# A change to a kernel

A Trainium2 kernel in raw Bass. Each change is traced through the code before it is run; then its result is given, and at the end why.

## The inputs

The reference program's inputs, by name, type and shape:

~~~text
x: float32 [128, 32, 512]
itok_B_78_3631: int32 [128]
itok_B_0_15: int32 [128]
itok_B_2_6: int32 [128]
L0_cond_log_dt: float32 [32]
L0_cond_C: float32 [32, 64, 2]
L0_cond_log_A_real: float32 [32, 64]
L0_cond_A_imag: float32 [32, 64]
L0_cond_D: float32 [32]
L1_cond_weights: float32 [16, 32, 32]
L2_cond_weights: float32 [16, 32, 32]
L3_cond_W_gate: float32 [1376, 512]
L3_cond_W_up: float32 [1376, 512]
L3_cond_W_down: float32 [512, 1376]
L3_cond_A_gate: float32 [1, 16, 16, 512]
L3_cond_B_gate: float32 [1, 16, 1376, 16]
L3_cond_A_up: float32 [1, 16, 16, 512]
L3_cond_B_up: float32 [1, 16, 1376, 16]
L3_cond_A_down: float32 [1, 16, 16, 1376]
L3_cond_B_down: float32 [1, 16, 512, 16]
~~~

## The kernel

This version passes the check below. Parts that the changes do not touch are left out, as marked.

~~~python
import math
from contextlib import ExitStack
import concourse.bass as bass
from concourse import mybir
ALU = mybir.AluOpType
ACT = mybir.ActivationFunctionType
F32 = mybir.dt.float32
F32R = mybir.dt.float32r
I32 = mybir.dt.int32
SP, ACTE = mybir.EngineType.SP, mybir.EngineType.Activation
B, C, T = 128, 32, 512
NS = 64
NCOND = 16
F = 1376
NA, RANK = 16, 16
P = 128
KT = T // P
FT = -(-F // P)
FTAIL = F - (FT - 1) * P
FP = FT * P
UI, UN = 32, T // 32
GB = P // C
NG = 2
BB = NG * GB
TB = BB * C
NBLK = B // BB
WGU = 2 * KT * FP
WCOLS = WGU + FT * T
NWC = 8
WC = WCOLS // NWC
NW0 = 2
NWP = 5
BJ = 2
BCH = [list(range(j, min(j + BJ, FT))) for j in range(0, FT, BJ)]
WA, WAD, WB, WBD = RANK * 2 * KT, RANK * FT, FT * 2 * P, T
XJ = (4, 7)
WBDJ = {1: (0, 1), 2: (2, 3), 3: (4, 5), 4: (6, 7)}
AGJ = {6: (0, 1, 2), 7: (3, 4, 5), 8: (6, 7)}
AGSJ = 9
BDJ = 5
CHJ = {2 * c - 1: c for c in range(2, len(BCH))}
MIXJ = (6, 9)
RESJ = 1
ROUND = 12582912.0
PIC = 3.1415925
C1 = 6.28125
C2 = 2.0 * math.pi - C1
K_ID, K_BLK = 0, 128
K_N = 384
K_T, K_PU, K_PV, K_S = 0, 512, 528, 560
K_PN = 568
UCOLS, VCOLS = C * UN, C * UI
X_SB = UCOLS
X_SBH = UCOLS + C
X_COS = UCOLS + 2 * C
X_CB = X_COS + UCOLS
X_V = X_CB + C
X_N = X_V + VCOLS
def cond_resid_kernel(nc, xT, x, lens, idx, ssm, dskip, cst, cstp, w1t, w2, wall, ta, tad, tb, tbd, out):
    kpad = nc.dram_tensor("kpad", (C, P + T), F32, kind="Internal").ap()
    x1p = nc.dram_tensor("x1p", (B * C, T), F32, kind="Internal").ap()
    tm_d = nc.dram_tensor("tm_d", (NCOND, C, 2, C), F32, kind="Internal").ap()
    x1p_bct = x1p.rearrange("(b c) t -> b c t", c=C)
    ctx = ExitStack()
    with ctx:
        def sem(name):
            return ctx.enter_context(nc.semaphore(name))
        def sbin(stack):
            return lambda name, shape, dt=F32: stack.enter_context(nc.sbuf_tensor(name, shape, dt))
        ps = ctx.enter_context(nc.psum_tensor("ps", [P, 8, 512], F32))
# ... lines 71 to 73 left out
        la = ps[:, 6, :]
# ... lines 75 to 77 left out
        wmp = ps[0:C, 5, :]
        def split_buffers(name, shape):
            hi = sbin(ctx)(name + "_hi", shape, F32R)
            with ExitStack() as raw_only:
                raw = sbin(raw_only)(name + "_raw", shape)
            return hi, raw, sbin(ctx)(name + "_lo", shape, F32R)
        sb = sbin(ctx)
        cs = sb("cs", [P, K_N])
# ... lines 86 to 88 left out
        w_hi, w_raw, w_lo = split_buffers("w", [P, WCOLS])
# ... lines 90 to 96 left out
        xs = sb("xs", [P, X_N])
        kk = sb("kk", [P, X_N])
        ex = sb("ex", [P, UCOLS + VCOLS])
        sm = sb("sm", [P, 24, C])
        zer = sb("zer", [C, P])
        kf = sb("kf", [UN, C, UI])
        wms = sb("wms", [C, NCOND, 2, C])
        w1s = sb("w1s", [C, NCOND, C])
        w2s = sb("w2s", [C, NCOND, C])
        prep.close()
        sb = sbin(conv)
        us = [sb("us_hi", [P, 4, KT * B], F32R), sb("us_lo", [P, 4, KT * B], F32R)]
# ... lines 109 to 111 left out
        ur = sb("ur", [P, 4, KT * B])
# ... lines 113 to 118 left out
        x1s = [sb("x1_hi", [P, T], F32R), sb("x1_lo", [P, T], F32R)]
        x3n = sb("x3n", [P, NG, T])
        xres = sb("xres", [P, NG, T])
        x3s = [sb("x3_hi", [P, KT, TB], F32R), sb("x3_lo", [P, KT, TB], F32R)]
        tsb = sb("tsb", [P, 2, TB])
        th = [sb("t_hi", [P, 2, TB], F32R), sb("t_lo", [P, 2, TB], F32R)]
# ... lines 125 to 129 left out
        io = sb("io", [P, 2, T])
        wbd = sb("wbd", [P, NG, 2, P], F32R)
        names = """pk cst small lens w12 zer kf kst kout wm wms tst u0 u1 tt0 tt1
            a1 dch ph ex tg kuv kps uhi thi usp0 usp1 usp2 usp3 tsp0 tsp1 tsp2 tsp3 whi wlo y0 y1 y2 y3
            ev0 ev1 ev2 ev3 yst0 yst1 done ag aghi aglo adg adhi adlo b0 b1 bhi blo bdg bdhi bdlo wbd
            xin xsum x1hi x1lo x3mm x3n x3t res x3hi x3lo la tm th tl gu silu mul ahi alo down
            tdone tdm tdth tdtl accd evac ost wz""".split() + [f"wl{n}" for n in range(NWC)]
        s = {n: sem("s_" + n) for n in names}
        def at(eng, value):
            return value if isinstance(value, int) else eng.snap(value)
# ... lines 140 to 144 left out
        def load_toeplitz(eng, h, p):
            src = kpad[bass.ds(h, 2), 0:T] if not isinstance(h, int) else kpad[h:h + 2, 0:T]
            src = bass.AP(src.tensor, src.offset, [[1, P], [P + T, 2], [1, T]])
            eng.dma_start(tr[:, 2 * p:2 * p + 2, :], src).then_inc(s[f"tt{p}"], 16)
        def rows_of(b):
            return b // GB, (b % GB) * C, (b % GB + 1) * C
        def entries(engine, i, which, count):
            row = ixs[0:1, bass.ds((i * 2 + which) * BB, BB)]
            _, values = nc.values_load_multi_w_load_instructions(row, engines=(engine,), min_val=0, max_val=count - 1)
            return [bass.ds(v, 1) for v in values]
        def load_ag(eng, e, batches):
            for b in batches:
                eng.dma_start(ag_raw[:, b * WA:(b + 1) * WA], ta[e[b]].rearrange("a p w -> (a p) w")
                              ).then_inc(s["ag"], 16)
        def load_wbd(eng, e, batches):
            for b in batches:
                g, p0, p1 = rows_of(b)
                eng.dma_start(wbd[p0:p1, g, :, p0:p1].bitcast(F32), tm_d[e[b]].rearrange("a c l d -> (a c) l d")
                              ).then_inc(s["wbd"], 16)
        def w_cols(n):
            return slice(n * WC, (n + 1) * WC)
        block = ctx.enter_context(nc.Block())
        @block.sync
        def _(sp):
# ... lines 169 to 184 left out
            sp.wait_ge(s["wms"], 2)
            sp.dma_start(tm_d.rearrange("s c l d -> c s l d"), wms[:]).then_inc(s["tst"], 16)
            first_mixes = entries(SP, 0, 1, NCOND)
            sp.wait_ge(s["wz"], 1)
            sp.wait_ge(s["tst"], 16)
            load_wbd(sp, first_mixes, range(BB))
            def conv_io(it, last):
                nxt = [at(sp, it * 4 + 4 + 2 * p) for p in range(2)]
                here = [at(sp, it * 4 + 2 * p) for p in range(2)]
                for p in range(2):
                    if not last:
                        sp.wait_ge(s[f"usp{2 * p}"], it + 1)
                        sp.wait_ge(s[f"usp{2 * p + 1}"], it + 1)
                        sp.dma_start(ur[:, 2 * p:2 * p + 2, :],
                                     xT[bass.ds(nxt[p], 2)].rearrange("c p w -> p c w")).then_inc(s[f"u{p}"], 16)
                        sp.wait_ge(s[f"tsp{2 * p}"], it + 1)
                        sp.wait_ge(s[f"tsp{2 * p + 1}"], it + 1)
                        load_toeplitz(sp, nxt[p], p)
                    sp.wait_ge(s[f"ev{2 * p}"], it + 1)
                    sp.wait_ge(s[f"ev{2 * p + 1}"], it + 1)
                    sp.dma_start(x1p_bct[:, bass.ds(here[p], 2), :], yo[:, 2 * p:2 * p + 2, :]
                                 ).then_inc(s[f"yst{p}"], 16)
            with sp.Fori(0, C // 4 - 1) as it:
                conv_io(it, False)
            conv_io(C // 4 - 1, True)
            sp.wait_ge(s["yst0"], 16 * C // 4)
            sp.wait_ge(s["yst1"], 16 * C // 4)
            sp.dma_start(io[:, 0, :], x1p[0:P, :]).then_inc(s["xin"], 16)
            sp.wait_ge(s["done"], 3)
            def load_adg(e, free):
                if free is not None:
                    sp.wait_ge(*free)
                for b in range(BB):
                    sp.dma_start(adg_raw[:, b * WAD:(b + 1) * WAD], tad[e[b]].rearrange("a p w -> (a p) w")
                                 ).then_inc(s["adg"], 16)
            def load_b(e, c, free):
                if free is not None:
                    sp.wait_ge(*free)
                o, w = BCH[c][0] * 2 * P, len(BCH[c]) * 2 * P
                for b in range(BB):
                    sp.dma_start(bg_raw[b * RANK:(b + 1) * RANK, c % 2, 0:w],
                                 tb[e[b], :, o:o + w].rearrange("a k w -> (a k) w")).then_inc(s[f"b{c % 2}"], 16)
            def load_bdg(e, free):
                if free is not None:
                    sp.wait_ge(*free)
                for b in range(BB):
                    sp.dma_start(bdg_raw[b * RANK:(b + 1) * RANK, :], tbd[e[b]].rearrange("a k w -> (a k) w")).then_inc(s["bdg"], 16)
            def load_x(i, g, stored=None):
                first = at(sp, i * TB + g * P)
                if stored is not None:
                    sp.wait_ge(s["ost"], stored)
                if g > 0:
                    sp.wait_ge(s["x1lo"], i * NG + g)
                sp.dma_start(io[:, 0, :], x1p[bass.ds(first, P), :]).then_inc(s["xin"], 16)
                sp.dma_start(io[:, 1, :], x[bass.ds(first, P), :]).then_inc(s["xin"], 16)
            def store_out(i):
                first = [at(sp, i * TB + g * P) for g in range(NG)]
                for g in range(NG):
                    sp.wait_ge(s["evac"], (i + 1) * NG + g + 1)
                    sp.dma_start(out[bass.ds(first[g], P), :], io[:, g, :]).then_inc(s["ost"], 16)
            def block_io(i, first, last):
                e = entries(SP, i, 0, NA)
                if first:
                    load_x(0, 1)
                load_b(e, 0, None if first else (s["gu"], (i - 1) * FT + BCH[-2][-1] + 1))
                load_b(e, 1, None if first else (s["gu"], i * FT))
                load_adg(e, None if first else (s["tdone"], i))
                load_bdg(e, None if first else (s["accd"], i))
                if not first:
                    store_out(i - 1)
                for c in range(2, len(BCH)):
                    load_b(e, c, (s["gu"], i * FT + BCH[c - 2][-1] + 1))
                    if c < 4 and not last:
                        load_x(i + 1, c - 2, i * 16 * NG if c == 2 and not first else None)
# ... lines 259 to 265 left out
        def _(pool):
            nc.gpsimd.memset(zer[:], 0.0).then_inc(s["zer"], 1)
            nc.gpsimd.memset(wbd[:].bitcast(F32), 0.0).then_inc(s["wz"], 1)
            for n in range(NWP):
                pool.wait_ge(s["whi"], n + 1)
                nc.gpsimd.tensor_tensor(w_lo[:, w_cols(n)], w_raw[:, w_cols(n)],
                                        w_hi[:, w_cols(n)].bitcast(F32), ALU.subtract).then_inc(s["wlo"], 1)
            def lows(it):
                for k in range(4):
                    pool.wait_ge(s["thi"], it * 4 + k + 1)
                    nc.gpsimd.tensor_tensor(ts_[1][:, k, :], tr[:, k, :], ts_[0][:, k, :].bitcast(F32),
                                            ALU.subtract).then_inc(s[f"tsp{k}"], 1)
            with pool.Fori(0, C // 4) as it:
                lows(it)
            for k in range(4):
                pool.wait_ge(s[f"tsp{k}"], C // 4)
            pool.wait_ge(s["yst0"], 16 * C // 4)
            pool.wait_ge(s["yst1"], 16 * C // 4)
            pool.sem_inc(s["done"], 1)
            pool.wait_ge(s["done"], 3)
            def block_sum(i, g):
                pool.wait_ge(s["xin"], (i * NG + g + 1) * 32)
                nc.gpsimd.tensor_tensor(io[:, 0, :], io[:, 0, :], io[:, 1, :], ALU.add).then_inc(s["xsum"], 1)
                pool.wait_ge(s["x1hi"], i * NG + g + 1)
                nc.gpsimd.tensor_tensor(x1s[1][:], io[:, 0, :], x1s[0][:].bitcast(F32),
                                        ALU.subtract).then_inc(s["x1lo"], 1)
            def ag_low(i):
                pool.wait_ge(s["aghi"], i + 1)
                nc.gpsimd.tensor_tensor(ag_lo[:], ag_raw[:], ag_hi[:].bitcast(F32), ALU.subtract
                                        ).then_inc(s["aglo"], 1)
            def bdg_low(i):
                pool.wait_ge(s["bdhi"], i + 1)
                nc.gpsimd.tensor_tensor(bdg_lo[:], bdg_raw[:], bdg_hi[:].bitcast(F32), ALU.subtract
                                        ).then_inc(s["bdlo"], 1)
            block_sum(0, 0)
            block_sum(0, 1)
            ag_low(0)
            def lows3(i, last):
                for j in range(FT):
                    m = P if j < FT - 1 else FTAIL
                    pool.wait_ge(s["ahi"], i * FT + j + 1)
                    nc.gpsimd.tensor_tensor(ac[1][0:m, j % 2, :], sg[0:m, j % 2, :], ac[0][0:m, j % 2, :].bitcast(F32),
                                            ALU.subtract).then_inc(s["alo"], 1)
                    if j in XJ and not last:
                        block_sum(i + 1, XJ.index(j))
                    if j == BDJ:
                        bdg_low(i)
                    if j == AGSJ and not last:
                        ag_low(i + 1)
            with pool.Fori(0, NBLK - 1) as i:
                lows3(i, False)
            lows3(NBLK - 1, True)
        @block.scalar
        def _(act):
            def w_high(chunks):
                for n in chunks:
                    act.wait_ge(s[f"wl{n}"], 16)
                    nc.scalar.activation(w_hi[:, w_cols(n)], w_raw[:, w_cols(n)], ACT.Copy).then_inc(s["whi"], 1)
# ... lines 324 to 340 left out
            act.dma_start(kpad[:, 0:P - 1], zer[:, 0:P - 1]).then_inc(s["kout"], 16)
            act.wait_ge(s["kf"], 1)
            act.dma_start(kpad[:, P - 1:P - 1 + T].rearrange("h (i j) -> i h j", j=UI), kf[:]).then_inc(s["kout"], 16)
            act.wait_ge(s["kout"], 32)
            for p in range(2):
                load_toeplitz(act, 2 * p, p)
            def highs(it, first):
                for k in range(4):
                    act.wait_ge(s[f"u{k // 2}"], it * 16 + 16)
                    if not first:
                        act.wait_ge(s[f"y{k}"], it)
                    nc.scalar.activation(us[0][:, k, :], ur[:, k, :], ACT.Copy).then_inc(s["uhi"], 1)
                    act.wait_ge(s[f"tt{k // 2}"], it * 16 + 16)
                    nc.scalar.activation(ts_[0][:, k, :], tr[:, k, :], ACT.Copy).then_inc(s["thi"], 1)
            act.wait_ge(s["tst"], 16)
            highs(0, True)
            with act.Fori(1, C // 4) as it:
                highs(it, False)
            for k in range(4):
                act.wait_ge(s[f"y{k}"], C // 4)
            act.sem_inc(s["done"], 1)
            act.wait_ge(s["done"], 3)
            def x1_hi(i, g, first=False):
                act.wait_ge(s["xsum"], i * NG + g + 1)
                if not first:
                    act.wait_ge(s["x3mm"], i * NG + g)
                nc.scalar.activation(x1s[0][:], io[:, 0, :], ACT.Copy).then_inc(s["x1hi"], 1)
            def x3_copy(i, g, first=False):
                act.wait_ge(s["x3mm"], i * NG + g + 1)
                if not first:
                    act.wait_ge(s["res"], i)
                nc.scalar.activation(x3n[:, g, :], x3p[g], ACT.Copy).then_inc(s["x3n"], 1)
            def residual(i):
                act.wait_ge(s["evac"], (i + 1) * NG)
                nc.scalar.activation(xres[:], x3n[:], ACT.Copy).then_inc(s["res"], 1)
            def ag_hi_(i):
                act.wait_ge(s["ag"], (i + 1) * 16 * BB)
                nc.scalar.activation(ag_hi[:], ag_raw[:], ACT.Copy).then_inc(s["aghi"], 1)
            def adg_hi_(i):
                act.wait_ge(s["adg"], (i + 1) * 16 * BB)
                nc.scalar.activation(adg_hi[:], adg_raw[:], ACT.Copy).then_inc(s["adhi"], 1)
            def bdg_hi_(i):
                act.wait_ge(s["bdg"], (i + 1) * 16 * BB)
                nc.scalar.activation(bdg_hi[:], bdg_raw[:], ACT.Copy).then_inc(s["bdhi"], 1)
            def b_hi(i, c):
                w = len(BCH[c]) * 2 * P
                act.wait_ge(s[f"b{c % 2}"], (i * (len(BCH) // 2) + c // 2 + 1) * 16 * BB)
                nc.scalar.activation(bg_hi[:, c % 2, 0:w], bg_raw[:, c % 2, 0:w], ACT.Copy).then_inc(s["bhi"], 1)
            def x3_hi(i):
                for g in range(NG):
                    act.wait_ge(s["x3t"], i * NG + g + 1)
                    nc.scalar.activation(x3s[0][:, :, g * P:(g + 1) * P],
                                         x3p[g].rearrange("p (k n) -> p k n", k=KT), ACT.Copy).then_inc(s["x3hi"], 1)
            def t_hi(i):
                act.wait_ge(s["tm"], i + 1)
                nc.scalar.activation(th[0][:], tsb[:], ACT.Copy).then_inc(s["th"], 1)
            def act_tile(i, j):
                m = P if j < FT - 1 else FTAIL
                act.wait_ge(s["gu"], i * FT + j + 1)
                nc.scalar.activation(sg[0:m, j % 2, :], wk[j % 2][0:m, 0:TB], ACT.Silu).then_inc(s["silu"], 1)
                act.wait_ge(s["mul"], i * FT + j + 1)
                nc.scalar.activation(ac[0][0:m, j % 2, :], sg[0:m, j % 2, :], ACT.Copy).then_inc(s["ahi"], 1)
            x1_hi(0, 0, True)
            x3_copy(0, 0, True)
            x1_hi(0, 1)
            x3_copy(0, 1, True)
            ag_hi_(0)
            b_hi(0, 0)
# ... lines 409 to 453 left out
        def _(dve):
            chain = [0]
            def link(ins):
                chain[0] += 1
                ins.then_inc(s["dch"], 1)
                dve.wait_ge(s["dch"], chain[0])
            V = nc.vector
            dve.wait_ge(s["a1"], 2)
            dve.wait_ge(s["cst"], 32)
            def v(n):
                return sm[:, n, :]
            DT, EA, A_, BI, TH = 0, 1, 2, 3, 4
# ... lines 466 to 470 left out
            def outer(dst, col, powers, n):
                return V.tensor_tensor(dst.rearrange("p (h n) -> p h n", n=n),
                                       v(col).unsqueeze(2).to_broadcast([P, C, n]),
                                       powers.unsqueeze(1).to_broadcast([P, C, n]), ALU.mult)
# ... lines 475 to 492 left out
            for lo, hi, _, top, bottom in parts:
                last = V.tensor_scalar(xs[:, lo:hi], xs[:, lo:hi], top, bottom, ALU.min, ALU.max)
            last.then_inc(s["ph"], 1)
            dve.wait_ge(s["lens"], 16)
            link(V.tensor_copy(lenf[:], leni[:]))
            link(V.tensor_scalar(mk[:], tvals, lenf[:, 0:1], None, ALU.is_lt))
            dve.wait_ge(s["w12"], 32)
            idc = cs[0:C, K_ID:K_ID + C].unsqueeze(1).to_broadcast([C, NCOND, C])
            V.tensor_tensor(w1s[:], w1s[:], idc, ALU.add)
            V.tensor_tensor(w2s[:], w2s[:], idc, ALU.add).then_inc(s["kst"], 1)
            dve.wait_ge(s["a1"], 4)
            OM, RC, EM, A2, I2, ER, EI, GR, GI, TR_, TI = 5, 6, 7, 8, 9, 10, 11, 12, 13, 14, 15
            T1, T2, PP, QQ = 16, 17, 18, 19
            link(V.tensor_scalar(v(OM), v(TH), -1.0, 1.0, ALU.mult, ALU.add))
            link(V.reciprocal(v(RC), v(OM)))
            link(V.scalar_tensor_tensor(out=v(EM), in0=v(TH), scalar=2.0, in1=v(RC), op0=ALU.mult, op1=ALU.mult))
            link(V.tensor_tensor(v(A2), v(EA), v(EA), ALU.mult))
            link(V.tensor_tensor(v(T1), aim, aim, ALU.mult))
            link(V.tensor_tensor(v(A2), v(A2), v(T1), ALU.add))
            link(V.reciprocal(v(I2), v(A2)))
            dve.wait_ge(s["tg"], 1)
            sb_, cb, sbh = xs[:, X_SB:X_SB + C], xs[:, X_CB:X_CB + C], xs[:, X_SBH:X_SBH + C]
            link(V.tensor_tensor(v(T1), sbh, sbh, ALU.mult))
            link(V.tensor_tensor(v(ER), v(EM), cb, ALU.mult))
            link(V.scalar_tensor_tensor(out=v(ER), in0=v(T1), scalar=-2.0, in1=v(ER), op0=ALU.mult, op1=ALU.add))
            link(V.scalar_tensor_tensor(out=v(EI), in0=v(EM), scalar=1.0, in1=sb_, op0=ALU.add, op1=ALU.mult))
            link(V.tensor_tensor(v(T1), v(EI), aim, ALU.mult))
            link(V.tensor_tensor(v(T2), v(ER), v(EA), ALU.mult))
            link(V.tensor_tensor(v(T1), v(T1), v(T2), ALU.subtract))
            link(V.tensor_tensor(v(GR), v(T1), v(I2), ALU.mult))
            link(V.tensor_tensor(v(T1), v(EI), v(EA), ALU.mult))
            link(V.tensor_tensor(v(T2), v(ER), aim, ALU.mult))
            link(V.tensor_tensor(v(T1), v(T1), v(T2), ALU.add))
            link(V.scalar_tensor_tensor(out=v(GI), in0=v(T1), scalar=-1.0, in1=v(I2), op0=ALU.mult, op1=ALU.mult))
            link(V.tensor_tensor(v(T1), cr, v(GR), ALU.mult))
            link(V.tensor_tensor(v(T2), ci, v(GI), ALU.mult))
            link(V.tensor_tensor(v(TR_), v(T1), v(T2), ALU.subtract))
            link(V.tensor_tensor(v(T1), cr, v(GI), ALU.mult))
            link(V.tensor_tensor(v(T2), ci, v(GR), ALU.mult))
            link(V.tensor_tensor(v(TI), v(T1), v(T2), ALU.add))
            sre, sim = csp[:, K_S:K_S + 1], csp[:, K_S + 1:K_S + 2]
            link(V.tensor_scalar(v(T1), v(TI), sim, None, ALU.mult))
            link(V.scalar_tensor_tensor(out=v(PP), in0=v(TR_), scalar=sre, in1=v(T1), op0=ALU.mult, op1=ALU.subtract))
            link(V.tensor_scalar(v(T2), v(TR_), sim, None, ALU.mult))
            link(V.scalar_tensor_tensor(out=v(QQ), in0=v(TI), scalar=sre, in1=v(T2), op0=ALU.mult, op1=ALU.add))
            us3, uc3 = kk[:, 0:UCOLS].rearrange("p (h n) -> p h n", n=UN), kk[:, UCOLS:2 * UCOLS].rearrange("p (h n) -> p h n", n=UN)
            V.tensor_tensor(us3, xs[:, 0:UCOLS].rearrange("p (h n) -> p h n", n=UN),
                            v(QQ).unsqueeze(2).to_broadcast([P, C, UN]), ALU.mult)
            link(V.tensor_tensor(uc3, xs[:, X_COS:X_COS + UCOLS].rearrange("p (h n) -> p h n", n=UN),
                                 v(PP).unsqueeze(2).to_broadcast([P, C, UN]), ALU.mult))
            link(V.tensor_tensor(kk[:, 0:UCOLS], kk[:, UCOLS:2 * UCOLS], kk[:, 0:UCOLS], ALU.subtract))
            V.tensor_tensor(kk[:, 0:UCOLS], kk[:, 0:UCOLS], ex[:, 0:UCOLS], ALU.mult)
            V.tensor_tensor(xs[:, X_V:X_N], xs[:, X_V:X_N], ex[:, UCOLS:], ALU.mult).then_inc(s["kuv"], 1)
            dve.wait_ge(s["wms"], 1)
            V.tensor_tensor(wms[:, :, 1, :].bitcast(F32R), wmp.rearrange("c (s d) -> c s d", d=C),
                            wms[:, :, 0, :], ALU.subtract).then_inc(s["wms"], 1)
            dve.wait_ge(s["kps"], 1)
            for n in range(2):
                last = V.tensor_scalar(kf[:].rearrange("i h j -> i (h j)")[:, n * 512:(n + 1) * 512], kp[n], 2.0,
                                       None, ALU.mult)
            link(last)
            dve.wait_ge(s["small"], 32)
            d0 = kf[0:1, :, 0:1].rearrange("i h j -> i (h j)")
            V.tensor_tensor(d0, d0, dsk[:], ALU.add).then_inc(s["kf"], 1)
            def w_low(chunks):
                for n in chunks:
                    dve.wait_ge(s["whi"], n + 1)
                    V.tensor_tensor(w_lo[:, w_cols(n)], w_raw[:, w_cols(n)],
                                    w_hi[:, w_cols(n)].bitcast(F32), ALU.subtract).then_inc(s["wlo"], 1)
            def evac(it, first):
                def u_low(k):
                    dve.wait_ge(s["uhi"], it * 4 + k + 1)
                    V.tensor_tensor(us[1][:, k, :], ur[:, k, :], us[0][:, k, :].bitcast(F32),
                                    ALU.subtract).then_inc(s[f"usp{k}"], 1)
                def out_of_psum(k):
                    dve.wait_ge(s[f"y{k}"], it + 1)
                    if not first:
                        dve.wait_ge(s[f"yst{k // 2}"], it * 16)
                    V.tensor_tensor(yo[:, k, :], yp[k], mk[:], ALU.mult).then_inc(s[f"ev{k}"], 1)
                u_low(0)
                u_low(1)
                u_low(2)
                out_of_psum(0)
                u_low(3)
                out_of_psum(1)
                if first:
                    w_low(range(NWP, NWC))
                out_of_psum(2)
                out_of_psum(3)
            evac(0, True)
# ... lines 583 to 590 left out
            def x3_lo(i):
                for g in range(NG):
                    dve.wait_ge(s["x3hi"], i * NG + g + 1)
                    V.tensor_tensor(x3s[1][:, :, g * P:(g + 1) * P], x3p[g].rearrange("p (k n) -> p k n", k=KT),
                                    x3s[0][:, :, g * P:(g + 1) * P].bitcast(F32), ALU.subtract
                                    ).then_inc(s["x3lo"], 1)
            def t_mask(i):
                dve.wait_ge(s["la"], i + 1)
                V.tensor_tensor(tsb[:], la.rearrange("p (u n) -> p u n", u=2),
                                blk.unsqueeze(1).to_broadcast([P, 2, TB]), ALU.mult).then_inc(s["tm"], 1)
            def t_low(i):
                dve.wait_ge(s["th"], i + 1)
                V.tensor_tensor(th[1][:], tsb[:], th[0][:].bitcast(F32), ALU.subtract).then_inc(s["tl"], 1)
            def b_low(i, c):
                w = len(BCH[c]) * 2 * P
                dve.wait_ge(s["bhi"], i * len(BCH) + c + 1)
                V.tensor_tensor(bg_lo[:, c % 2, 0:w], bg_raw[:, c % 2, 0:w],
                                bg_hi[:, c % 2, 0:w].bitcast(F32), ALU.subtract).then_inc(s["blo"], 1)
            def adg_low(i):
                dve.wait_ge(s["adhi"], i + 1)
                V.tensor_tensor(adg_lo[:], adg_raw[:], adg_hi[:].bitcast(F32), ALU.subtract
                                ).then_inc(s["adlo"], 1)
            def act_mul(i, j):
                m = P if j < FT - 1 else FTAIL
                dve.wait_ge(s["silu"], i * FT + j + 1)
                V.tensor_tensor(sg[0:m, j % 2, :], sg[0:m, j % 2, :], wk[j % 2][0:m, TB:2 * TB], ALU.mult
                                ).then_inc(s["mul"], 1)
            b_low(0, 0)
            x3_lo(0)
            t_mask(0)
            t_low(0)
# ... lines 622 to 651 left out
        @block.tensor
        def _(pe):
            mm = nc.tensor.matmul
            pe.wait_ge(s["kst"], 1)
            for c in range(NCOND):
                last = mm(wmp[:, c * C:(c + 1) * C], w1s[:, c, :], w2s[:, c, :], start=True, stop=True)
            last.then_inc(s["wm"], 1)
            pe.wait_ge(s["kuv"], 1)
            for h in range(C):
                n, o = h // (C // 2), h % (C // 2) * UI
                last = mm(kp[n][:, o:o + UI], kk[:, h * UN:(h + 1) * UN],
                          xs[:, X_V + h * UI:X_V + (h + 1) * UI], start=True, stop=True)
            last.then_inc(s["kps"], 1)
            PASSES = ((0, 0), (0, 1), (1, 0))
            def conv_block(it, first):
                for k in range(4):
                    pe.wait_ge(s[f"usp{k}"], it + 1)
                    pe.wait_ge(s[f"tsp{k}"], it + 1)
                    if not first:
                        pe.wait_ge(s[f"ev{k}"], it)
                    for c in range(KT):
                        for a, b in PASSES:
                            last = mm(yp[k][:, c * P:T], us[a][:, k, c * P:(c + 1) * P], ts_[b][:, k, 0:T - c * P],
                                      start=(c == 0 and a + b == 0), stop=(c == KT - 1 and a == 1))
                    last.then_inc(s[f"y{k}"], 1)
            conv_block(0, True)
            with pe.Fori(1, C // 4) as it:
                conv_block(it, False)
            pe.wait_ge(s["wlo"], NWC)
            def mix(i, g):
                pe.wait_ge(s["x1lo"], i * NG + g + 1)
                pe.wait_ge(s["wbd"], (i + 1) * 16 * BB)
                for n, (a, b) in enumerate(PASSES):
                    last = mm(x3p[g], wbd[:, g, a, :], x1s[b][:], start=(n == 0), stop=(n == 2))
                last.then_inc(s["x3mm"], 1)
            def transposes(i, g):
                pe.wait_ge(s["x3n"], i * NG + g + 1)
                for k in range(KT):
                    last = nc.tensor.transpose(x3p[g][:, k * P:(k + 1) * P], x3n[:, g, k * P:(k + 1) * P], ident)
                last.then_inc(s["x3t"], 1)
            def lora_a(i):
                for u in range(2):
                    for k in range(KT):
                        for a, b in PASSES:
                            w = (ag_hi[:], ag_lo[:])[a].rearrange("p (n w) -> p n w", w=2 * KT)[:, :, u * KT + k]
                            last = mm(la[:, u * TB:(u + 1) * TB], w, x3s[b][:, k, :],
                                      start=(u == 0 and k == 0 and a + b == 0), stop=(k == KT - 1 and a == 1),
                                      skip_group_check=True)
                last.then_inc(s["la"], 1)
            def gate_up(i, j):
                m = P if j < FT - 1 else FTAIL
                c = j // BJ
                out_ = [wk[j % 2][0:m, u * TB:(u + 1) * TB] for u in range(2)]
                for u in range(2):
                    for k in range(KT):
                        for a, b in PASSES:
                            mm(out_[u], wgu[a][:, u, k, j * P:j * P + m], x3s[b][:, k, :],
                               start=(u == 0 and k == 0 and a + b == 0), stop=False, skip_group_check=True)
                if j == 0:
                    pe.wait_ge(s["tl"], i + 1)
                if j % BJ == 0:
                    pe.wait_ge(s["blo"], i * len(BCH) + c + 1)
                for u in range(2):
                    for a, b in PASSES:
                        o = (j % BJ * 2 + u) * P
                        rows = (bg_hi[:, c % 2, o:o + m], bg_lo[:, c % 2, o:o + m])[a]
                        last = mm(out_[u], rows, th[b][:, u, :],
                                  start=False, stop=(u == 1 and a == 1), skip_group_check=True)
                last.then_inc(s["gu"], 1)
# ... lines 721 to 725 left out
                def project(a, b):
                    for g in range(NG):
                        mm(acc[g], act_[a][:, g * P:(g + 1) * P], wdn[b][0:m, j, :],
                           start=(j == 0 and a + b == 0), stop=False, skip_group_check=True)
# ... lines 730 to 739 left out
            def lora_b_down(i):
                for g in range(NG):
                    for a, b in PASSES:
                        rows = (bdg_hi[:], bdg_lo[:])[b]
                        last = mm(acc[g], tdt[a][:, g * P:(g + 1) * P], rows, start=False, stop=(a == 1),
                                  skip_group_check=True)
                last.then_inc(s["accd"], 1)
            for g in range(NG):
                mix(0, g)
                transposes(0, g)
            pe.wait_ge(s["x3lo"], NG)
            pe.wait_ge(s["aglo"], 1)
            lora_a(0)
            gate_up(0, 0)
            def pe_block(i, last):
                for j in range(1, FT):
                    if j >= 2:
                        pe.wait_ge(s["mul"], i * FT + j - 1)
                    gate_up(i, j)
                    if j == 1:
                        pe.wait_ge(s["evac"], (i + 1) * NG)
                    if j - 1 in MIXJ and not last:
                        transposes(i + 1, MIXJ.index(j - 1))
                    pe.wait_ge(s["ahi"], i * FT + j)
                    down(i, j - 1)
                    if j in MIXJ and not last:
                        mix(i + 1, MIXJ.index(j))
                pe.wait_ge(s["ahi"], i * FT + FT)
                down(i, FT - 1)
                if not last:
                    pe.wait_ge(s["x3lo"], i * NG + 2 * NG)
                    pe.wait_ge(s["aglo"], i + 2)
                    lora_a(i + 1)
                if not last:
                    pe.wait_ge(s["mul"], i * FT + FT)
                    gate_up(i + 1, 0)
                pe.wait_ge(s["tdtl"], i + 1)
                pe.wait_ge(s["bdlo"], i + 1)
                lora_b_down(i)
# ... lines 779 to 781 left out
def kernel(**inputs):
# ... lines 783 to 788 left out
    xT = x.transpose(1, 2, 0).reshape(C, KT, P, B)[:, :, ::-1].transpose(0, 2, 1, 3).reshape(C, P, KT * B)
    def twice(a):
        return np.concatenate([a.T, a.T], axis=0)
    ssm = np.stack([twice(g["L0_cond_log_A_real"]), twice(g["L0_cond_A_imag"]), twice(g["L0_cond_C"][..., 0]),
                    twice(g["L0_cond_C"][..., 1]), np.broadcast_to(g["L0_cond_log_dt"], (P, C))], axis=1)
    cst = np.zeros((P, K_N), np.float32)
# ... lines 795 to 807 left out
    def hidden(w):
        o = np.zeros((P, KT, FP), np.float32)
        o[:, :, :F] = w.T.reshape(KT, P, F).transpose(1, 0, 2)
        return o.reshape(P, KT * FP)
# ... lines 812 to 834 left out
    for name, a in arrays.items():
        a = np.ascontiguousarray(a)
        feeds["in_" + name] = a
        args.append(nc.dram_tensor("in_" + name, a.shape, mb.dt.from_np(a.dtype), kind="ExternalInput").ap())
    args.append(nc.dram_tensor("out_x", (B * C, T), mb.dt.from_np(np.dtype("float32")), kind="ExternalOutput").ap())
# ... lines 840 to 843 left out
~~~

## The check

Each version is built for the chip and then run in the instruction-level simulator with its race detector on. The run must end, and the outputs must be finite and agree with the reference within bounds. A version can fail by a data race, a semaphore race, a deadlock, NaN or inf, wrong values, a read of memory that it has not written, or a refusal by the build. The simulator fills memory that was never written with NaN and refuses most reads of bytes that still belong to an earlier tile.

## Change 1, to the kernel above

~~~diff
--- before.py
+++ after.py
@@ -29,7 +29,7 @@
 NWC = 8
 WC = WCOLS // NWC
 NW0 = 2
-NWP = 5
+NWP = 4
 BJ = 2
 BCH = [list(range(j, min(j + BJ, FT))) for j in range(0, FT, BJ)]
 WA, WAD, WB, WBD = RANK * 2 * KT, RANK * FT, FT * 2 * P, T
@@ -130,9 +130,9 @@
         io = sb("io", [P, 2, T])
         wbd = sb("wbd", [P, NG, 2, P], F32R)
         names = """pk cst small lens w12 zer kf kst kout wm wms tst u0 u1 tt0 tt1
-            a1 dch ph ex tg kuv kps uhi thi usp0 usp1 usp2 usp3 tsp0 tsp1 tsp2 tsp3 whi wlo y0 y1 y2 y3
+            a1 dch ph ex tg kuv kps uhi thi usp0 usp1 usp2 usp3 tsp0 tsp1 tsp2 tsp3 whi wlo wlv y0 y1 y2 y3
             ev0 ev1 ev2 ev3 yst0 yst1 done ag aghi aglo adg adhi adlo b0 b1 bhi blo bdg bdhi bdlo wbd
-            xin xsum x1hi x1lo x3mm x3n x3t res x3hi x3lo la tm th tl gu silu mul ahi alo down
+            xin xr xsum x1hi x1lo x3mm x3n x3t res x3hi x3lo la tm th tl gu silu mul ahi alo down
             tdone tdm tdth tdtl accd evac ost wz""".split() + [f"wl{n}" for n in range(NWC)]
         s = {n: sem("s_" + n) for n in names}
         def at(eng, value):
@@ -188,15 +188,21 @@
             sp.wait_ge(s["wz"], 1)
             sp.wait_ge(s["tst"], 16)
             load_wbd(sp, first_mixes, range(BB))
-            def conv_io(it, last):
+            def conv_io(it, first, last):
                 nxt = [at(sp, it * 4 + 4 + 2 * p) for p in range(2)]
                 here = [at(sp, it * 4 + 2 * p) for p in range(2)]
+                def load_u(p):
+                    sp.wait_ge(s[f"usp{2 * p}"], it + 1)
+                    sp.wait_ge(s[f"usp{2 * p + 1}"], it + 1)
+                    sp.dma_start(ur[:, 2 * p:2 * p + 2, :],
+                                 xT[bass.ds(nxt[p], 2)].rearrange("c p w -> p c w")).then_inc(s[f"u{p}"], 16)
+                if first:
+                    load_u(0)
+                    load_u(1)
                 for p in range(2):
                     if not last:
-                        sp.wait_ge(s[f"usp{2 * p}"], it + 1)
-                        sp.wait_ge(s[f"usp{2 * p + 1}"], it + 1)
-                        sp.dma_start(ur[:, 2 * p:2 * p + 2, :],
-                                     xT[bass.ds(nxt[p], 2)].rearrange("c p w -> p c w")).then_inc(s[f"u{p}"], 16)
+                        if not first:
+                            load_u(p)
                         sp.wait_ge(s[f"tsp{2 * p}"], it + 1)
                         sp.wait_ge(s[f"tsp{2 * p + 1}"], it + 1)
                         load_toeplitz(sp, nxt[p], p)
@@ -204,9 +210,10 @@
                     sp.wait_ge(s[f"ev{2 * p + 1}"], it + 1)
                     sp.dma_start(x1p_bct[:, bass.ds(here[p], 2), :], yo[:, 2 * p:2 * p + 2, :]
                                  ).then_inc(s[f"yst{p}"], 16)
-            with sp.Fori(0, C // 4 - 1) as it:
-                conv_io(it, False)
-            conv_io(C // 4 - 1, True)
+            conv_io(0, True, False)
+            with sp.Fori(1, C // 4 - 1) as it:
+                conv_io(it, False, False)
+            conv_io(C // 4 - 1, False, True)
             sp.wait_ge(s["yst0"], 16 * C // 4)
             sp.wait_ge(s["yst1"], 16 * C // 4)
             sp.dma_start(io[:, 0, :], x1p[0:P, :]).then_inc(s["xin"], 16)
@@ -245,7 +252,8 @@
             def block_io(i, first, last):
                 e = entries(SP, i, 0, NA)
                 if first:
-                    load_x(0, 1)
+                    sp.dma_start(xres[:, 0, :], x1p[P:2 * P, :]).then_inc(s["xr"], 16)
+                    sp.dma_start(xres[:, 1, :], x[P:2 * P, :]).then_inc(s["xr"], 16)
                 load_b(e, 0, None if first else (s["gu"], (i - 1) * FT + BCH[-2][-1] + 1))
                 load_b(e, 1, None if first else (s["gu"], i * FT))
                 load_adg(e, None if first else (s["tdone"], i))
@@ -266,10 +274,20 @@
         def _(pool):
             nc.gpsimd.memset(zer[:], 0.0).then_inc(s["zer"], 1)
             nc.gpsimd.memset(wbd[:].bitcast(F32), 0.0).then_inc(s["wz"], 1)
-            for n in range(NWP):
+            pool.wait_ge(s["w12"], 32)
+            pool.wait_ge(s["cst"], 32)
+            idc = cs[0:C, K_ID:K_ID + C].unsqueeze(1).to_broadcast([C, NCOND, C])
+            nc.gpsimd.tensor_tensor(w1s[:], w1s[:], idc, ALU.add).then_inc(s["kst"], 1)
+            nc.gpsimd.tensor_tensor(w2s[:], w2s[:], idc, ALU.add).then_inc(s["kst"], 1)
+            def w_low(n):
                 pool.wait_ge(s["whi"], n + 1)
-                nc.gpsimd.tensor_tensor(w_lo[:, w_cols(n)], w_raw[:, w_cols(n)],
-                                        w_hi[:, w_cols(n)].bitcast(F32), ALU.subtract).then_inc(s["wlo"], 1)
+                nc.gpsimd.tensor_tensor(w_lo[:, w_cols(n)], w_raw[:, w_cols(n)], w_hi[:, w_cols(n)].bitcast(F32),
+                                        ALU.subtract).then_inc(s["wlo"], 1)
+            w_low(0)
+            pool.wait_ge(s["tg"], 1)
+            nc.gpsimd.tensor_tensor(xs[:, X_V:X_N], xs[:, X_V:X_N], ex[:, UCOLS:], ALU.mult).then_inc(s["kuv"], 1)
+            for n in range(1, NWP):
+                w_low(n)
             def lows(it):
                 for k in range(4):
                     pool.wait_ge(s["thi"], it * 4 + k + 1)
@@ -284,7 +302,7 @@
             pool.sem_inc(s["done"], 1)
             pool.wait_ge(s["done"], 3)
             def block_sum(i, g):
-                pool.wait_ge(s["xin"], (i * NG + g + 1) * 32)
+                pool.wait_ge(s["xin"], (i * NG + g) * 32)
                 nc.gpsimd.tensor_tensor(io[:, 0, :], io[:, 0, :], io[:, 1, :], ALU.add).then_inc(s["xsum"], 1)
                 pool.wait_ge(s["x1hi"], i * NG + g + 1)
                 nc.gpsimd.tensor_tensor(x1s[1][:], io[:, 0, :], x1s[0][:].bitcast(F32),
@@ -297,9 +315,9 @@
                 pool.wait_ge(s["bdhi"], i + 1)
                 nc.gpsimd.tensor_tensor(bdg_lo[:], bdg_raw[:], bdg_hi[:].bitcast(F32), ALU.subtract
                                         ).then_inc(s["bdlo"], 1)
-            block_sum(0, 0)
-            block_sum(0, 1)
             ag_low(0)
+            for n in range(NWP + 2, NWC):
+                w_low(n)
             def lows3(i, last):
                 for j in range(FT):
                     m = P if j < FT - 1 else FTAIL
@@ -341,18 +359,21 @@
             act.dma_start(kpad[:, 0:P - 1], zer[:, 0:P - 1]).then_inc(s["kout"], 16)
             act.wait_ge(s["kf"], 1)
             act.dma_start(kpad[:, P - 1:P - 1 + T].rearrange("h (i j) -> i h j", j=UI), kf[:]).then_inc(s["kout"], 16)
+            for k in range(4):
+                act.wait_ge(s[f"u{k // 2}"], 16)
+                nc.scalar.activation(us[0][:, k, :], ur[:, k, :], ACT.Copy).then_inc(s["uhi"], 1)
             act.wait_ge(s["kout"], 32)
+            act.wait_ge(s["tst"], 16)
             for p in range(2):
                 load_toeplitz(act, 2 * p, p)
             def highs(it, first):
                 for k in range(4):
-                    act.wait_ge(s[f"u{k // 2}"], it * 16 + 16)
                     if not first:
+                        act.wait_ge(s[f"u{k // 2}"], it * 16 + 16)
                         act.wait_ge(s[f"y{k}"], it)
-                    nc.scalar.activation(us[0][:, k, :], ur[:, k, :], ACT.Copy).then_inc(s["uhi"], 1)
+                        nc.scalar.activation(us[0][:, k, :], ur[:, k, :], ACT.Copy).then_inc(s["uhi"], 1)
                     act.wait_ge(s[f"tt{k // 2}"], it * 16 + 16)
                     nc.scalar.activation(ts_[0][:, k, :], tr[:, k, :], ACT.Copy).then_inc(s["thi"], 1)
-            act.wait_ge(s["tst"], 16)
             highs(0, True)
             with act.Fori(1, C // 4) as it:
                 highs(it, False)
@@ -360,11 +381,11 @@
                 act.wait_ge(s[f"y{k}"], C // 4)
             act.sem_inc(s["done"], 1)
             act.wait_ge(s["done"], 3)
-            def x1_hi(i, g, first=False):
+            def x1_hi(i, g, first=False, xin=io):
                 act.wait_ge(s["xsum"], i * NG + g + 1)
                 if not first:
                     act.wait_ge(s["x3mm"], i * NG + g)
-                nc.scalar.activation(x1s[0][:], io[:, 0, :], ACT.Copy).then_inc(s["x1hi"], 1)
+                nc.scalar.activation(x1s[0][:], xin[:, 0, :], ACT.Copy).then_inc(s["x1hi"], 1)
             def x3_copy(i, g, first=False):
                 act.wait_ge(s["x3mm"], i * NG + g + 1)
                 if not first:
@@ -402,7 +423,7 @@
                 nc.scalar.activation(ac[0][0:m, j % 2, :], sg[0:m, j % 2, :], ACT.Copy).then_inc(s["ahi"], 1)
             x1_hi(0, 0, True)
             x3_copy(0, 0, True)
-            x1_hi(0, 1)
+            x1_hi(0, 1, xin=xres)
             x3_copy(0, 1, True)
             ag_hi_(0)
             b_hi(0, 0)
@@ -458,6 +479,10 @@
                 ins.then_inc(s["dch"], 1)
                 dve.wait_ge(s["dch"], chain[0])
             V = nc.vector
+            def w_low(n):
+                dve.wait_ge(s["whi"], n + 1)
+                V.tensor_tensor(w_lo[:, w_cols(n)], w_raw[:, w_cols(n)], w_hi[:, w_cols(n)].bitcast(F32),
+                                ALU.subtract).then_inc(s["wlv"], 1)
             dve.wait_ge(s["a1"], 2)
             dve.wait_ge(s["cst"], 32)
             def v(n):
@@ -496,69 +521,58 @@
             dve.wait_ge(s["lens"], 16)
             link(V.tensor_copy(lenf[:], leni[:]))
             link(V.tensor_scalar(mk[:], tvals, lenf[:, 0:1], None, ALU.is_lt))
-            dve.wait_ge(s["w12"], 32)
-            idc = cs[0:C, K_ID:K_ID + C].unsqueeze(1).to_broadcast([C, NCOND, C])
-            V.tensor_tensor(w1s[:], w1s[:], idc, ALU.add)
-            V.tensor_tensor(w2s[:], w2s[:], idc, ALU.add).then_inc(s["kst"], 1)
             dve.wait_ge(s["a1"], 4)
             OM, RC, EM, A2, I2, ER, EI, GR, GI, TR_, TI = 5, 6, 7, 8, 9, 10, 11, 12, 13, 14, 15
-            T1, T2, PP, QQ = 16, 17, 18, 19
+            T1, T2, PP, QQ, XA, XB = 16, 17, 18, 19, 20, 22
+            pair = lambda n: sm[:, n:n + 2, :]
+            twice = lambda a: a.unsqueeze(1).to_broadcast([P, 2, C])
+            V.tensor_tensor(v(A2), v(EA), v(EA), ALU.mult)
+            V.tensor_tensor(v(T1), aim, aim, ALU.mult)
             link(V.tensor_scalar(v(OM), v(TH), -1.0, 1.0, ALU.mult, ALU.add))
+            V.tensor_tensor(v(A2), v(A2), v(T1), ALU.add)
             link(V.reciprocal(v(RC), v(OM)))
+            V.reciprocal(v(I2), v(A2))
             link(V.scalar_tensor_tensor(out=v(EM), in0=v(TH), scalar=2.0, in1=v(RC), op0=ALU.mult, op1=ALU.mult))
-            link(V.tensor_tensor(v(A2), v(EA), v(EA), ALU.mult))
-            link(V.tensor_tensor(v(T1), aim, aim, ALU.mult))
-            link(V.tensor_tensor(v(A2), v(A2), v(T1), ALU.add))
-            link(V.reciprocal(v(I2), v(A2)))
             dve.wait_ge(s["tg"], 1)
             sb_, cb, sbh = xs[:, X_SB:X_SB + C], xs[:, X_CB:X_CB + C], xs[:, X_SBH:X_SBH + C]
-            link(V.tensor_tensor(v(T1), sbh, sbh, ALU.mult))
+            V.tensor_tensor(v(T1), sbh, sbh, ALU.mult)
+            V.scalar_tensor_tensor(out=v(EI), in0=v(EM), scalar=1.0, in1=sb_, op0=ALU.add, op1=ALU.mult)
             link(V.tensor_tensor(v(ER), v(EM), cb, ALU.mult))
             link(V.scalar_tensor_tensor(out=v(ER), in0=v(T1), scalar=-2.0, in1=v(ER), op0=ALU.mult, op1=ALU.add))
-            link(V.scalar_tensor_tensor(out=v(EI), in0=v(EM), scalar=1.0, in1=sb_, op0=ALU.add, op1=ALU.mult))
-            link(V.tensor_tensor(v(T1), v(EI), aim, ALU.mult))
-            link(V.tensor_tensor(v(T2), v(ER), v(EA), ALU.mult))
-            link(V.tensor_tensor(v(T1), v(T1), v(T2), ALU.subtract))
-            link(V.tensor_tensor(v(GR), v(T1), v(I2), ALU.mult))
-            link(V.tensor_tensor(v(T1), v(EI), v(EA), ALU.mult))
-            link(V.tensor_tensor(v(T2), v(ER), aim, ALU.mult))
-            link(V.tensor_tensor(v(T1), v(T1), v(T2), ALU.add))
-            link(V.scalar_tensor_tensor(out=v(GI), in0=v(T1), scalar=-1.0, in1=v(I2), op0=ALU.mult, op1=ALU.mult))
-            link(V.tensor_tensor(v(T1), cr, v(GR), ALU.mult))
-            link(V.tensor_tensor(v(T2), ci, v(GI), ALU.mult))
-            link(V.tensor_tensor(v(TR_), v(T1), v(T2), ALU.subtract))
-            link(V.tensor_tensor(v(T1), cr, v(GI), ALU.mult))
-            link(V.tensor_tensor(v(T2), ci, v(GR), ALU.mult))
-            link(V.tensor_tensor(v(TI), v(T1), v(T2), ALU.add))
+            V.tensor_tensor(pair(XA), pair(ER), twice(aim), ALU.mult)
+            link(V.tensor_tensor(pair(XB), pair(ER), twice(v(EA)), ALU.mult))
+            V.tensor_tensor(v(GR), v(XA + 1), v(XB), ALU.subtract)
+            link(V.scalar_tensor_tensor(out=v(GI), in0=v(XB + 1), scalar=-1.0, in1=v(XA), op0=ALU.mult, op1=ALU.subtract))
+            link(V.tensor_tensor(pair(GR), pair(GR), twice(v(I2)), ALU.mult))
+            V.tensor_tensor(pair(XA), pair(GR), twice(cr), ALU.mult)
+            link(V.tensor_tensor(pair(XB), pair(GR), twice(ci), ALU.mult))
+            V.tensor_tensor(v(TR_), v(XA), v(XB + 1), ALU.subtract)
+            link(V.tensor_tensor(v(TI), v(XA + 1), v(XB), ALU.add))
             sre, sim = csp[:, K_S:K_S + 1], csp[:, K_S + 1:K_S + 2]
-            link(V.tensor_scalar(v(T1), v(TI), sim, None, ALU.mult))
-            link(V.scalar_tensor_tensor(out=v(PP), in0=v(TR_), scalar=sre, in1=v(T1), op0=ALU.mult, op1=ALU.subtract))
+            V.tensor_scalar(v(T1), v(TI), sim, None, ALU.mult)
             link(V.tensor_scalar(v(T2), v(TR_), sim, None, ALU.mult))
+            V.scalar_tensor_tensor(out=v(PP), in0=v(TR_), scalar=sre, in1=v(T1), op0=ALU.mult, op1=ALU.subtract)
             link(V.scalar_tensor_tensor(out=v(QQ), in0=v(TI), scalar=sre, in1=v(T2), op0=ALU.mult, op1=ALU.add))
+            dve.wait_ge(s["wms"], 1)
+            V.tensor_tensor(wms[:, :, 1, :].bitcast(F32R), wmp.rearrange("c (s d) -> c s d", d=C),
+                            wms[:, :, 0, :], ALU.subtract).then_inc(s["wms"], 1)
             us3, uc3 = kk[:, 0:UCOLS].rearrange("p (h n) -> p h n", n=UN), kk[:, UCOLS:2 * UCOLS].rearrange("p (h n) -> p h n", n=UN)
             V.tensor_tensor(us3, xs[:, 0:UCOLS].rearrange("p (h n) -> p h n", n=UN),
                             v(QQ).unsqueeze(2).to_broadcast([P, C, UN]), ALU.mult)
             link(V.tensor_tensor(uc3, xs[:, X_COS:X_COS + UCOLS].rearrange("p (h n) -> p h n", n=UN),
                                  v(PP).unsqueeze(2).to_broadcast([P, C, UN]), ALU.mult))
             link(V.tensor_tensor(kk[:, 0:UCOLS], kk[:, UCOLS:2 * UCOLS], kk[:, 0:UCOLS], ALU.subtract))
-            V.tensor_tensor(kk[:, 0:UCOLS], kk[:, 0:UCOLS], ex[:, 0:UCOLS], ALU.mult)
-            V.tensor_tensor(xs[:, X_V:X_N], xs[:, X_V:X_N], ex[:, UCOLS:], ALU.mult).then_inc(s["kuv"], 1)
-            dve.wait_ge(s["wms"], 1)
-            V.tensor_tensor(wms[:, :, 1, :].bitcast(F32R), wmp.rearrange("c (s d) -> c s d", d=C),
-                            wms[:, :, 0, :], ALU.subtract).then_inc(s["wms"], 1)
-            dve.wait_ge(s["kps"], 1)
+            V.tensor_tensor(kk[:, 0:UCOLS], kk[:, 0:UCOLS], ex[:, 0:UCOLS], ALU.mult).then_inc(s["kuv"], 1)
+            w_low(NWP)
             for n in range(2):
+                dve.wait_ge(s["kps"], n + 1)
                 last = V.tensor_scalar(kf[:].rearrange("i h j -> i (h j)")[:, n * 512:(n + 1) * 512], kp[n], 2.0,
                                        None, ALU.mult)
             link(last)
             dve.wait_ge(s["small"], 32)
             d0 = kf[0:1, :, 0:1].rearrange("i h j -> i (h j)")
             V.tensor_tensor(d0, d0, dsk[:], ALU.add).then_inc(s["kf"], 1)
-            def w_low(chunks):
-                for n in chunks:
-                    dve.wait_ge(s["whi"], n + 1)
-                    V.tensor_tensor(w_lo[:, w_cols(n)], w_raw[:, w_cols(n)],
-                                    w_hi[:, w_cols(n)].bitcast(F32), ALU.subtract).then_inc(s["wlo"], 1)
+            w_low(NWP + 1)
             def evac(it, first):
                 def u_low(k):
                     dve.wait_ge(s["uhi"], it * 4 + k + 1)
@@ -569,14 +583,17 @@
                     if not first:
                         dve.wait_ge(s[f"yst{k // 2}"], it * 16)
                     V.tensor_tensor(yo[:, k, :], yp[k], mk[:], ALU.mult).then_inc(s[f"ev{k}"], 1)
-                u_low(0)
-                u_low(1)
-                u_low(2)
-                out_of_psum(0)
-                u_low(3)
+                if first:
+                    for k in range(4):
+                        u_low(k)
+                    out_of_psum(0)
+                else:
+                    u_low(0)
+                    u_low(1)
+                    u_low(2)
+                    out_of_psum(0)
+                    u_low(3)
                 out_of_psum(1)
-                if first:
-                    w_low(range(NWP, NWC))
                 out_of_psum(2)
                 out_of_psum(3)
             evac(0, True)
@@ -615,6 +632,11 @@
                 dve.wait_ge(s["silu"], i * FT + j + 1)
                 V.tensor_tensor(sg[0:m, j % 2, :], sg[0:m, j % 2, :], wk[j % 2][0:m, TB:2 * TB], ALU.mult
                                 ).then_inc(s["mul"], 1)
+            for g, (xin, loaded) in enumerate(((io, "xin"), (xres, "xr"))):
+                dve.wait_ge(s[loaded], 32)
+                V.tensor_tensor(xin[:, 0, :], xin[:, 0, :], xin[:, 1, :], ALU.add).then_inc(s["xsum"], 1)
+                dve.wait_ge(s["x1hi"], g + 1)
+                V.tensor_tensor(x1s[1][:], xin[:, 0, :], x1s[0][:].bitcast(F32), ALU.subtract).then_inc(s["x1lo"], 1)
             b_low(0, 0)
             x3_lo(0)
             t_mask(0)
@@ -652,16 +674,17 @@
         @block.tensor
         def _(pe):
             mm = nc.tensor.matmul
-            pe.wait_ge(s["kst"], 1)
+            pe.wait_ge(s["kst"], 2)
             for c in range(NCOND):
                 last = mm(wmp[:, c * C:(c + 1) * C], w1s[:, c, :], w2s[:, c, :], start=True, stop=True)
             last.then_inc(s["wm"], 1)
-            pe.wait_ge(s["kuv"], 1)
+            pe.wait_ge(s["kuv"], 2)
             for h in range(C):
                 n, o = h // (C // 2), h % (C // 2) * UI
                 last = mm(kp[n][:, o:o + UI], kk[:, h * UN:(h + 1) * UN],
                           xs[:, X_V + h * UI:X_V + (h + 1) * UI], start=True, stop=True)
-            last.then_inc(s["kps"], 1)
+                if (h + 1) % (C // 2) == 0:
+                    last.then_inc(s["kps"], 1)
             PASSES = ((0, 0), (0, 1), (1, 0))
             def conv_block(it, first):
                 for k in range(4):
@@ -677,7 +700,6 @@
             conv_block(0, True)
             with pe.Fori(1, C // 4) as it:
                 conv_block(it, False)
-            pe.wait_ge(s["wlo"], NWC)
             def mix(i, g):
                 pe.wait_ge(s["x1lo"], i * NG + g + 1)
                 pe.wait_ge(s["wbd"], (i + 1) * 16 * BB)
@@ -750,7 +772,10 @@
             pe.wait_ge(s["x3lo"], NG)
             pe.wait_ge(s["aglo"], 1)
             lora_a(0)
+            pe.wait_ge(s["wlo"], NWP)
+            pe.wait_ge(s["wlv"], 2)
             gate_up(0, 0)
+            pe.wait_ge(s["wlo"], NWC - 2)
             def pe_block(i, last):
                 for j in range(1, FT):
                     if j >= 2:
~~~

### Trace

1. Hunks in diff order.
 - `NWP` 5 to 4; new semaphores `wlv`, `xr`.
 - SP `conv_io`: trip 0 is peeled and loads both halves of `ur` first.
 - `block_io`: the first group-1 load goes to `xres` on `xr` instead of `io` on `xin`.
 - Pool: takes the `w1s`/`w2s` adds (`kst` twice), the `xs` V product (`kuv`) and `w_lo` chunks 0..3, 6, 7. Its `xin` threshold drops by 32, and its two block-0 sums go.
 - Activation: the first `us[0]` copies move before `kout`, the `tst` wait moves before the Toeplitz loads, and `x1_hi` gains a source.
 - DVE: regrouped coefficient chain with `sm` slots 20..23, earlier `wms` subtract, chunks 4 and 5 on `wlv`, `kps` in two steps, first `u_low` calls grouped, both block-0 sums.
 - PE: `kst` 2, `kuv` 2, two `kps` increments, weight waits moved to around `gate_up(0, 0)`.

2. Weight chunks. `WGU` = 2*4*1408 = 11264, `WCOLS` = 11264 + 11*512 = 16896, `WC` = 2112. Pool makes 0..3, then `range(NWP + 2, NWC)` = 6, 7. DVE makes 4 and 5. All eight are covered once. `gate_up(0, 0)` reads up to column 7*1408 + 128 = 9984, inside chunk 4 (ends 10560). It waits `wlo` 4 and `wlv` 2. Gate/up weights end at 11264, in chunk 5 (ends 12672). The down weights reach chunks 6 and 7, and `pe.wait_ge(s["wlo"], NWC - 2)` = 6 precedes `pe_block`. Each semaphore has one incrementing engine, so a count names its chunks. `mix`, `transposes` and `lora_a` do not read `w`, so the removed early wait leaves none of them exposed.

3. Could `w_low(4)` on DVE wait for a `whi` 5 that comes after `kf`? The `w_high` calls are left out. In the earlier code, DVE waits `whi` 8 inside `evac(0, True)`, before `out_of_psum(2)`. The printed Activation code from the `kf` wait through its conv loop makes no `w_high` call, and that loop needs y counts dependent on `ev`. So all eight come before the `kf` wait. Nothing printed makes them depend on the new DVE position. Pool's `whi` 1 wait follows its `kst` work, so it does not hold up PE's mixes.

4. Pool's preparation. `w12` and `cst` are waited before `w1s`, `w2s` and `idc` are used. PE waits both `kst` increments. All Pool operands are in SBUF, legal for that engine. The V product reads `xs` and `ex` after `tg` 1. DVE also had `a1` 4 before its read of `ex`. Does `tg` cover the exponential? The writer of `ex` lies in unprinted Activation lines. If it precedes the increment there, the engine's strict FIFO covers it; its place cannot be read. This remains a small open risk. DVE touches `ex[:, 0:UCOLS]` and `xs` below `X_V`, disjoint from Pool. `kuv` 2 requires one increment from each engine.

5. DVE chain. The Trainium skill's VectorE page warns that DRAIN does not make a same-engine read-after-write safe, so each dependence needs a completion wait.
 - `A2` and `T1` complete before `link(OM)` returns; their sum completes before `link(RC)` returns; `I2` then reads it. `EM` is linked before use.
 - `T1` and `EI` are followed by linked `ER`, then linked updated `ER`.
 - `pair(XA)` gives (ER*aim, EI*aim), `pair(XB)` gives (ER*EA, EI*EA). `GR` = EI*aim - ER*EA and `GI` = -EI*EA - ER*aim match the old formulas before the common `I2` factor.
 - The next pairs give `TR_` = cr*GR - ci*GI and `TI` = cr*GI + ci*GR. Links stand before each reader. `PP` reads `T1` after linked `T2`.
 - Slots 20..23 fit `[P, 24, C]`. No printed line uses them otherwise; the left-out DVE lines cannot be checked.

6. PSUM and kernel generation. The moved `wms` subtract reads `wmp` while PE has finished its mixes and is stopped at `kuv` 2, whose DVE increment comes later. `kps` rises after h = 15 and h = 31. DVE reads `kp[0]` while PE may write `kp[1]`. DVE takes 512 columns from each, so each fills a 2 KiB bank and two distinct ones need two banks; the definition is left out. The final `kps` wait precedes the `kf` completion.

7. Early `us` writes over preparation memory. `us_hi` takes 4*512*4 = 8192 bytes and `us_lo` the next 8192, at the start of the space freed by `prep.close()`. Preparation sizes are `xs` 8576, `kk` 8576, `ex` 6144, `sm` 3072, `zer` 512. Thus `zer` starts no earlier than 26368, `kf` at 26880 and `wms` at 30976 from that base. Can the early copies hit a DMA source still being read by `kout` or `tst`? No: `us_lo` ends at 16384. The overwritten `xs` and `kk` have finished through `kuv`, `kps` and `kf`. Toeplitz tiles still follow `kout` 32, and now `tst` 16 as well.

8. Conv handshake. At trip 0, `u0` and `u1` are 16. Activation raises `uhi` to 4, and DVE runs all four `u_low` before waiting on `y0`. SP may then load channels 4..7, giving 32. Trip 1 waits 32 and `y{k}` 1. Middle trip 3 waits 64 and y 3. SP's loop ends at 6, loading channels 28..31; Activation trip 7 waits 128. The final SP trip only stores. No circular wait at trip 0: `load_u(1)` needs only `usp2` and `usp3`, neither of which needs an output evacuation there.

9. Block-0 sums. DVE waits `xin` 32, writes `io[:, 0]`, raises `xsum` to 1, and waits `x1hi` 1 before reading the sum back; Activation needed that sum complete. Then `xr` 32 covers both halves of `xres`. Activation's second `x1_hi` waits `xsum` 2 and `x3mm` 1, so mix 0 has finished with both `x1s` buffers before reuse. `x1_hi(0, 1, xin=xres)` names the right source. The two `xres` DMAs are issued after `done` 3 and both `yst` waits. A later `residual(0)` write follows `x3_copy(0, 1)`, hence `x3mm` 2 and `x1lo` 2.

10. Is the lowered threshold too low? Block 0 puts 32 on `xin`. `load_x(1, 0)` brings 64, equal to (2+0)*32; `load_x(1, 1)` brings 96. At i = 15 the waits are 960 and 992: 32 for block 0 plus 64 per later block gives 928 + 32 and 928 + 64. `load_x(1, 0)` follows `gu` 2, which implies both mixes and therefore `x1lo` 2, so overwriting `io` is safe. Pool's third `xsum` and `x1lo` come behind `ahi` 5, not beside DVE's first two.

11. Pool after `done`: `ag_low(0)` needs `aghi`, reached after DVE's sums and two mixes. PE can do `lora_a(0)`, then `gate_up(0, 0)`, then waits `wlo` 6 from Pool's remaining chunks. Those need no `gate_up` result. No cycle forms.

12. The riskiest new access is the early `us` write; `act.wait_ge(s["kf"], 1)` and the byte offsets close it. Reuse of `xres` is closed by `xr` 32 and later by `x3mm` 2. The remaining uncertainty is the unseen `ex` ordering and unseen scratch uses. The printed lines forecast a pass.

Verdict before the run: it passes the check (chance of passing: 79 in 100).

### Result

The version passed the check.

## Why change 1 passed

A near version failed with a semaphore race:

~~~text
SemaphoreRace: DVE (I-2568) waits for semaphore $161 s_xin >= 32, which can be met by SP (I-387) (incremented it to 32) and also by SP (I-463) (incremented it to 64): on hardware the wait may pass after either.
~~~

From that version to this one:

~~~diff
--- before.py
+++ after.py
@@ -133,5 +133,5 @@
             a1 dch ph ex tg kuv kps uhi thi usp0 usp1 usp2 usp3 tsp0 tsp1 tsp2 tsp3 whi wlo wlv y0 y1 y2 y3
             ev0 ev1 ev2 ev3 yst0 yst1 done ag aghi aglo adg adhi adlo b0 b1 bhi blo bdg bdhi bdlo wbd
-            xin xsum x1hi x1lo x3mm x3n x3t res x3hi x3lo la tm th tl gu silu mul ahi alo down
+            xin xr xsum x1hi x1lo x3mm x3n x3t res x3hi x3lo la tm th tl gu silu mul ahi alo down
             tdone tdm tdth tdtl accd evac ost wz""".split() + [f"wl{n}" for n in range(NWC)]
         s = {n: sem("s_" + n) for n in names}
@@ -253,6 +253,6 @@
                 e = entries(SP, i, 0, NA)
                 if first:
-                    sp.dma_start(xres[:, 0, :], x1p[P:2 * P, :]).then_inc(s["xin"], 16)
-                    sp.dma_start(xres[:, 1, :], x[P:2 * P, :]).then_inc(s["xin"], 16)
+                    sp.dma_start(xres[:, 0, :], x1p[P:2 * P, :]).then_inc(s["xr"], 16)
+                    sp.dma_start(xres[:, 1, :], x[P:2 * P, :]).then_inc(s["xr"], 16)
                 load_b(e, 0, None if first else (s["gu"], (i - 1) * FT + BCH[-2][-1] + 1))
                 load_b(e, 1, None if first else (s["gu"], i * FT))
@@ -303,5 +303,5 @@
             pool.wait_ge(s["done"], 3)
             def block_sum(i, g):
-                pool.wait_ge(s["xin"], (i * NG + g + 1) * 32)
+                pool.wait_ge(s["xin"], (i * NG + g) * 32)
                 nc.gpsimd.tensor_tensor(io[:, 0, :], io[:, 0, :], io[:, 1, :], ALU.add).then_inc(s["xsum"], 1)
                 pool.wait_ge(s["x1hi"], i * NG + g + 1)
@@ -633,6 +633,6 @@
                 V.tensor_tensor(sg[0:m, j % 2, :], sg[0:m, j % 2, :], wk[j % 2][0:m, TB:2 * TB], ALU.mult
                                 ).then_inc(s["mul"], 1)
-            for g, xin in enumerate((io, xres)):
-                dve.wait_ge(s["xin"], (g + 1) * 32)
+            for g, (xin, loaded) in enumerate(((io, "xin"), (xres, "xr"))):
+                dve.wait_ge(s[loaded], 32)
                 V.tensor_tensor(xin[:, 0, :], xin[:, 0, :], xin[:, 1, :], ALU.add).then_inc(s["xsum"], 1)
                 dve.wait_ge(s["x1hi"], g + 1)
~~~

The break could most easily come in the block-0 loads. The group-1 pair targets `xres`, so it need not wait for `io` to be free and is issued straight after `done` 3. The earlier `load_x(0, 1)` waited `sp.wait_ge(s["x1lo"], i * NG + g)`, that is `x1lo` 1, which put its increments behind the consumer's `xin` 32 wait.

The near version dropped that wait but kept both pairs on `xin`. The message names the DVE wait for 32, met by SP (I-387) raising it to 32 and by SP (I-463) raising it to 64. The rule behind the message, for a `>=` wait that counts DMA increments: an increment that the wait did not count must be ordered after that wait or after the increments that it counted. The Trainium skill's DMA page adds that two DMAs in flight on one semaphore can fill each other's count.

Here group 1 uses `.then_inc(s["xr"], 16)` and DVE waits `s[loaded]` 32 for each source. `xin` reaches 64 only through `load_x(1, 0)`, which follows `gu` 2, hence both mixes, `x1lo` 2 and DVE's `xin` wait. Since block 0 now gives `xin` 32 instead of 64, `(i * NG + g) * 32` matches: 64 and 96 for block 1, 960 and 992 for block 15. The simulator pass shows no chip run.

The trace in hindsight. The forecast was right. Steps 9 and 10 decided it, with the `xr` 32 wait, the recounted `xin` values and the `gu` 2 order. Neither step asked what a shared `xin` would do while both block-0 pairs are in flight, which is the risk the near run shows. Step 3 rested on unprinted `w_high` calls, step 4 on where `ex` is written, step 5 on unseen scratch use, step 6 on the left-out `kp` definition, and step 7 on the left-out layout between `prep` and `conv`. The pass settles in the simulator the doubts about `ex` and the `sm` slots.

To carry over. When a prefetch moves to its own buffer and loses the wait that guarded the old one, check whether its increments can now reach a semaphore both before an earlier wait on it has passed and before the increments which that wait counts. If it gets its own semaphore, recount every later threshold on the old one.
